# A change to a kernel

A Trainium2 kernel in raw Bass. Each change is traced through the code before it is run; then its result is given, and at the end why.

## The inputs

From the reference program:

~~~python
kernel_name = 'mk_decoder_postln_d1_seqx_r8_a140e9'
~~~

The reference program's inputs, by name, type and shape:

~~~text
x: float32 [32, 100, 128]
ctx_1024: float32 [32, 1444, 128]
L0_attn_W_r: float32 [128, 128]
L0_attn_b_r: float32 [128]
L0_attn_W_k: float32 [128, 128]
L0_attn_b_k: float32 [128]
L0_attn_W_v: float32 [128, 128]
L0_attn_b_v: float32 [128]
L0_attn_W_g: float32 [128, 128]
L0_attn_b_g: float32 [128]
L0_attn_W_o: float32 [128, 128]
L0_attn_b_o: float32 [128]
L0_attn_decay: float32 [16, 1, 1]
L0_attn_eta: float32 [16, 1, 1]
L0_attn_time_mix_r: float32 [1, 1, 128]
L0_attn_time_mix_k: float32 [1, 1, 128]
L0_attn_time_mix_v: float32 [1, 1, 128]
L0_attn_time_mix_g: float32 [1, 1, 128]
L0_attn_gn_weight: float32 [128]
L0_attn_gn_bias: float32 [128]
L0_xattn_Wq: float32 [128, 128]
L0_xattn_bq: float32 [128]
L0_xattn_Wk: float32 [128, 128]
L0_xattn_bk: float32 [128]
L0_xattn_Wv: float32 [128, 128]
L0_xattn_bv: float32 [128]
L0_xattn_Wo: float32 [128, 128]
L0_xattn_bo: float32 [128]
L0_ffn_gate_w: float32 [8, 128]
L0_ffn_gate_b: float32 [8]
L0_ffn_w1: float32 [8, 128, 128]
L0_ffn_b1: float32 [8, 128]
L0_ffn_w2: float32 [8, 128, 128]
L0_ffn_b2: float32 [8, 128]
L0_ffn_w3: float32 [8, 128, 128]
L0_ffn_b3: float32 [8, 128]
~~~

## The kernel

This version passes the check below. Parts that the changes do not touch are left out, as marked.

~~~python
from contextlib import ExitStack
import concourse.bass as bass
from concourse import mybir
F32 = mybir.dt.float32
BF16 = mybir.dt.bfloat16
I32 = mybir.dt.int32
U32 = mybir.dt.uint32
ALU = mybir.AluOpType
ACT = mybir.ActivationFunctionType
AX = mybir.AxisListType
RMAX = bass.bass_isa.ReduceOp.max
B, T, C = 32, 100, 128
H, D = 16, 8
S = 1444
E = 8
# ... lines 16 to 18 left out
Q4 = 4
NQ = H // Q4
KT = (S + 127) // 128
LAST = S - (KT - 1) * 128
VW = D + 1
ARENA = 42080
UC = 8 * T
KC = (482, 482, 480)
KV = 6
NU = KT * 2
SS = 3
# ... lines 30 to 47 stand in the diff
NCH = len(CHORES)
CHORE = {name: i for i, (_, name) in enumerate(CHORES)}
def rows_of(t):
    return LAST if t == KT - 1 else 128
def build(nc, xT, ctxT, Wrkvg, mix, WoT, vec_c, bias_t, dec_in, eta_in,
          Wq, Wk, Wv, Wxo, gate_wT, gate_b, dec_all_in, headsel_in, mask_in, w1, w2, w3, b12, b3, ident_in, iota_in, out):
    with ExitStack() as ctx:
        def sb(name, shape, dt=F32):
            return ctx.enter_context(nc.sbuf_tensor(name, shape, dt))
        def sem(name):
            return ctx.enter_context(nc.semaphore(name))
        v_d = nc.dram_tensor("v_d", (B, 128, KT * H * VW), F32).ap()
        k_d = nc.dram_tensor("k_d", (B, C, S), F32).ap()
        ident = sb("ident", [128, 128])
        iota = sb("iota", [128, E])
        mix_s = sb("mix_s", [C, 4])
        mixc_s = sb("mixc_s", [C, 4])
        wo_s = sb("wo_s", [C, C])
        wog = sb("wog", [C, C])
        vecc = sb("vecc", [C, 9])
        bo2 = sb("bo2", [C, 1])
        bias_s = sb("bias_s", [T, 2, C])
        dec = sb("dec", [128, Q4])
        root_eta = sb("root_eta", [128, Q4])
        wq_s = sb("wq_s", [C, C])
        wk_s = sb("wk_s", [C, C])
        wv_s = sb("wv_s", [C, C])
        wxo_s = sb("wxo_s", [C, C])
        gw_s = sb("gw_s", [C, E])
# ... lines 77 to 84 stand in the diff
        qabs = sb("qabs", [C, B])
        kabs = sb("kabs", [C, 2])
        kbound = sb("kbound", [C, B])
        top_bound = sb("top_bound", [H, 1])
        xo = sb("xo", [128, B * C])
        arena = sb("arena", [128, ARENA])
        def view(off, n, dt=F32, rows=128):
            v = arena[0:rows, off:off + n]
            if dt != F32:
                v = v.bitcast(dt)
            return v
        at = [0]
        def carve(n):
            o = at[0]
            at[0] += n
            assert at[0] <= ARENA, at[0]
            return o
        def per_batch(v):
            return v.rearrange("p (b n) -> p b n", b=G)
        rkv = view(carve((T + 1) * 96), (T + 1) * 96).rearrange("p (t n) -> p t n", n=96)
# ... lines 105 to 113 stand in the diff
        gT = xo[:, 0:T * B]
        x2in = xo[0:T, :].rearrange("p (b n) -> p b n", b=B)
        at[0] = stage2
        ctx_s = [view(carve(S), S) for _ in range(2)]
        kbuf = [view(carve(S), S) for _ in range(2)]
        vbuf = [view(carve(KT * H * VW), KT * H * VW).rearrange("p (k h n) -> p k h n", k=KT, h=H) for _ in range(2)]
        dk = view(carve((T + 1) * 32), (T + 1) * 32).rearrange("p (t n) -> p t n", n=32)
        kk = view(carve(T * Q4), T * Q4).rearrange("p (t h) -> p t h", h=Q4)
        over_kT = at[0]
        kT = [view(carve(S), S) for _ in range(2)]
        vst = [view(carve(KT * H * VW), KT * H * VW).rearrange("p (k n) -> p k n", k=KT) for _ in range(2)]
        qT = view(carve(B * T), B * T)
        qbd = [view(carve(Q4 * T), Q4 * T).rearrange("p (j t) -> p j t", j=Q4) for _ in range(2)]
        acc_s = view(carve(4 * T), 4 * T)
        rden = view(carve(H), H, rows=T)
        attn = view(carve(C), C, rows=T).rearrange("p (h d) -> p h d", h=H)
        attnT = view(carve(T), T)
        xTt = view(carve((T + 1) * B), (T + 1) * B)
        at[0] = over_kT
        wrkvg = view(carve(4 * C), 4 * C).rearrange("p (w n) -> p w n", w=4)
# ... lines 134 to 141 stand in the diff
        x1T = [view(carve(GT), GT) for _ in range(2)]
        bst = view(carve(64), 64)
        bns1 = [view(carve(32), 32) for _ in range(2)]
        assert at[0] <= over_wkv
        at[0] = 0
        dif = [view(carve(UC), UC) for _ in range(2)]
        rmax = view(carve(2 * UC), 2 * UC)
        amax = view(carve(2 * UC), 2 * UC)
        assert at[0] <= over_wkv
        pexp = [view(carve(UC), UC) for _ in range(NP)]
# ... lines 152 to 155 left out
        at[0] = stage2
# ... lines 157 to 163 left out
        ps = ctx.enter_context(nc.psum_tensor("ps", [128, 8, 512], F32))
        wrkvg_in = sem("wrkvg_in")
        consts_in = sem("consts_in")
# ... lines 167 to 170 left out
        evacuated = sem("evacuated")
        turned = sem("turned")
        sig_done = sem("sig_done")
        kv_squared = sem("kv_squared")
# ... lines 175 to 180 stand in the diff
        step_ss = sem("step_ss")
        step_n = sem("step_n")
# ... lines 183 to 189 stand in the diff
        v_out = [sem(f"v_out{i}") for i in range(2)]
        k_out = [sem(f"k_out{i}") for i in range(2)]
        v_in = [sem(f"v_in{i}") for i in range(2)]
        k_in = [sem(f"k_in{i}") for i in range(2)]
        clip_sig = sem("clip_sig")
        clip_flag = sem("clip_flag")
# ... lines 196 to 211 left out
        amax_ready = sem("amax_ready")
# ... lines 213 to 258 left out
        def passed(eng):
            eng.sem_inc(waits_passed, 1)
        def chained(eng, sm, base):
            n = [0]
            def link(ins):
                n[0] += 1
                ins.then_inc(sm, 1)
                eng.wait_ge(sm, base + n[0])
            return link, n
        N_STEP = 13
        @block.sync
        def _(sp):
            def load_ctx(b, u):
                sp.dma_start(ctx_s[u][:, :], ctxT[bass.ds(b, 1)].rearrange("o c n -> (o c) n")
                             ).then_inc(ctx_in[u], 16)
            for dst, src in ((wrkvg, Wrkvg), (mix_s[:], mix)):
# ... lines 275 to 282 stand in the diff
            load_ctx(0, 0)
            load_ctx(1, 1)
            def store_kv(b, u, nxt):
                sp.wait_ge(kv_posted, KV * (b + 1))
                passed(sp)
                load_ctx(nxt, u)
                sp.wait_ge(kv_copied, KV * (b + 1) + 3)
                passed(sp)
                sp.dma_start(v_d[bass.ds(b, 1)].rearrange("o p n -> (o p) n"),
                             vbuf[u].rearrange("p k h n -> p (k h n)")).then_inc(v_out[u], 16)
                sp.wait_ge(kv_copied, KV * (b + 2))
                passed(sp)
                sp.dma_start(k_d[bass.ds(b, 1)].rearrange("o p n -> (o p) n"), kbuf[u][:, :]).then_inc(k_out[u], 16)
            def load_k(b, u):
                sp.dma_start(kT[u][:, :], k_d[bass.ds(b, 1)].rearrange("o p n -> (o p) n")).then_inc(k_in[u], 16)
            def load_v(b, u):
                sp.dma_start(vst[u].rearrange("p k n -> p (k n)"),
                             v_d[bass.ds(b, 1)].rearrange("o p n -> (o p) n")).then_inc(v_in[u], 16)
# ... lines 301 to 305 left out
            sp.wait_ge(proj_done, NUN + NCK)
# ... lines 307 to 312 left out
            for dst, src in zip(wexp, (w1, w2, w3)):
                sp.dma_start(dst[:, :, :], src.rearrange("e d o -> d e o")).then_inc(experts_in, 16)
# ... lines 315 to 331 left out
            with sp.If(redo):
                sp.wait_ge(chore_taken, NCH * B)
                with sp.Fori(0, B) as b:
                    sp.wait_ge(g_taken, NCH * b + 1)
                    passed(sp)
                    sp.dma_start(kT[0][:, :], k_d[bass.ds(b, 1)].rearrange("o p n -> (o p) n")).then_inc(g_in, 16)
                    sp.dma_start(vst[0].rearrange("p k n -> p (k n)"),
                                 v_d[bass.ds(b, 1)].rearrange("o p n -> (o p) n")).then_inc(g_in, 16)
# ... lines 340 to 349 left out
        def _(pe):
            def project_kv(b, u):
                pe.wait_ge(ctx_in[u], 8 * (b - u) + 16)
                for i in range(3):
                    pe.wait_ge(kv_copied, KV * b + i + 1)
# ... lines 355 to 359 left out
                for i in range(3):
                    pe.wait_ge(kv_copied, KV * b + 3 + i + 1)
# ... lines 362 to 370 left out
                nc.tensor.matmul(o, w_prev[:, w, :], xTt[:, 32 * t0:32 * (t0 + n)], start=False, stop=True
                                 ).then_inc(proj_done, 1)
            pe.wait_ge(mixed_w, 2)
            for i, (w, c) in enumerate(UNITS):
# ... lines 375 to 381 stand in the diff
                project_kv(2 * i, 0)
                project_kv(2 * i + 1, 1)
            pe.wait_ge(kv_copied, KV * (B + 1))
            for i, (w, c) in enumerate(GUNITS):
                project(NUN + i, w, c)
            pe.wait_ge(evacuated, NUN + NCK)
            def output_projection(g, u):
                if g >= 2:
                    pe.wait_ge(og_ready, g - 1)
                nc.tensor.matmul(ps[:, u, 0:GT], wog[:], wkvT[:, g * GT:(g + 1) * GT], start=True, stop=True
# ... lines 392 to 413 left out
            pe.wait_ge(wog_ready, 1)
# ... lines 415 to 436 left out
            def scores(u, n):
                t, slot = n // 2, n % SS
                m = rows_of(t)
                for i in range(2):
                    lo = 32 * (2 * (n % 2) + i)
# ... lines 442 to 498 left out
            nc.tensor.matmul(ps[0:H, 0, 0:B], headsel[:], kbound[:, :], start=True, stop=True).then_inc(bound_posted, 1)
            take_chore(B - 1, "sums")
            pe.wait_ge(bound_taken, 1)
            nc.tensor.transpose(ps[0:1, 0, 64:64 + H], top_bound[:, :], ident[0:H, 0:H]).then_inc(bound_posted, 1)
# ... lines 503 to 597 left out
        def _(act):
            def evacuate(i, w, c):
                t0, n = CHUNKS[c]
                act.wait_ge(proj_done, i + 1)
                src = ps[:, i % NBK, 0:32 * n]
                if w == 3:
                    nc.scalar.activation(gT[:, 32 * t0:32 * (t0 + n)], src, ACT.Silu, bias=vecc[:, 5:6]
                                         ).then_inc(evacuated, 1)
                    return
                if i >= NEV:
# ... lines 608 to 639 stand in the diff
                    act.wait_ge(v_out[u], 8 * (b - u) + 16)
                if part == 3:
                    act.wait_ge(k_out[u], 8 * (b - u) + 16)
                if part < 3:
                    n = 4 if part < 2 else 3
                    last = nc.scalar.activation(vbuf[u][:, 4 * part:4 * part + n, :, 0:D],
                                                ps[:, part, 0:n * C].rearrange("p (k h d) -> p k h d", k=n, d=D), ACT.Copy)
                    if part == 2:
                        last = nc.scalar.activation(vbuf[u][0:LAST, KT - 1, :, 0:D],
                                                    ps[0:LAST, 2, 384:512].rearrange("p (h d) -> p h d", d=D), ACT.Copy)
                else:
                    o, w = sum(KC[:part - 3]), KC[part - 3]
                    last = nc.scalar.activation(kbuf[u][:, o:o + w], ps[:, part, 0:w], ACT.Identity, bias=vecc[:, 1:2])
                last.then_inc(kv_copied, 1)
            act.wait_ge(vbuf_set, 1)
# ... lines 655 to 660 stand in the diff
                                         ).then_inc(step_n, 1)
                with act.Fori(0, B // 2) as i:
                    for u in range(2):
                        for part in range(KV):
                            copy_kv(2 * i + u, u, part)
# ... lines 666 to 697 stand in the diff
            def x1T_copy(g, u):
                act.wait_ge(x1T_posted, g + 1)
                if g >= 2:
                    act.wait_ge(q_posted, g - 1)
                nc.scalar.activation(x1T[u][:, :], ps[:, 4 + u, 0:GT], ACT.Copy).then_inc(x1T_ready, 1)
            def x1_std(g):
                act.wait_ge(var_ready, g + 2)
                o = 32 * (g % 2)
                nc.scalar.activation(bst[0:T, o + 8:o + 12], bst[0:T, o:o + 8].rearrange("p (h n) -> p h n", n=2)[:, :, 1],
                                     ACT.Sqrt, bias=eps_s[0:T]).then_inc(std_ready, 1)
# ... lines 708 to 719 left out
            def exps(b):
                first = isinstance(b, int) and b == 0
                for n in range(NU):
# ... lines 723 to 726 left out
                    nc.scalar.activation(pexp[n % NP][0:m, :].rearrange("p (a n) -> p a n", a=2),
                                         ps[0:m, 2 * (n % SS):2 * (n % SS) + 2, 0:4 * T], ACT.Exp,
                                         scale=float(D) ** -0.5).then_inc(exp_done, 1)
# ... lines 730 to 736 left out
            with act.If(redo):
                with act.Fori(0, B) as b:
                    for n in range(NU):
# ... lines 740 to 743 left out
                        nc.scalar.activation(pexp[n % NP][0:m, :], dif[n % 2][0:m, :], ACT.Exp,
                                             scale=float(D) ** -0.5).then_inc(g_exp, 1)
            def std(o):
                nc.scalar.activation(sm3[:, o + 40:o + 44],
                                     sm3[:, o + 32:o + 40].rearrange("p (h n) -> p h n", n=2)[:, :, 1],
                                     ACT.Sqrt, bias=eps_s[0:T]).then_inc(std3, 1)
# ... lines 750 to 782 left out
        def _(pool):
            for u in range(2):
                last = nc.gpsimd.memset(vbuf[u][:, :, :, :], 1.0)
            last.then_inc(vbuf_set, 1)
# ... lines 787 to 803 stand in the diff
                with pool.Fori(0, B) as b:
                    pool.wait_ge(g_rmax, b + 1)
                    passed(pool)
                    nc.gpsimd.partition_all_reduce(amax[:, :], rmax[:, :], 128, RMAX).then_inc(amax_ready, 1)
                    pool.wait_ge(amax_ready, b + 2)
                    passed(pool)
        @block.vector
        def _(dve):
            V = nc.vector
# ... lines 813 to 826 stand in the diff
            V.tensor_tensor(w_now[:, :, :], wrkvg[:, :, :], mix_s[:].unsqueeze(2).broadcast_to([C, 4, C]),
                            ALU.mult).then_inc(mixed_w, 1)
            V.tensor_tensor(w_prev[:, :, :], wrkvg[:, :, :], mixc_s[:].unsqueeze(2).broadcast_to([C, 4, C]),
                            ALU.mult).then_inc(mixed_w, 1)
            def turn(i, w, c):
                t0, n = CHUNKS[c]
# ... lines 833 to 870 stand in the diff
            link(V.tensor_tensor(clip_test[:, 1, :], hd, hd, ALU.mult))
            link(V.tensor_scalar(clip_test[:, 2, :], clip_test[:, 1, :], -1.0, 1.0, ALU.mult, ALU.add))
            link(V.tensor_tensor(clip_test[:, 2, :], clip_test[:, 2, :], clip_test[:, 0, :], ALU.mult))
# ... lines 874 to 888 stand in the diff
                return v.unsqueeze(2).broadcast_to([128, 4, D, D])
            def over_j(v):
# ... lines 891 to 905 stand in the diff
                    link(V.tensor_tensor(pr4, st4[0], over_i(vec_of(rkv, t, 32)), ALU.mult))
                    link(V.tensor_reduce(pred, pr4, AX.X, ALU.add))
                    link(V.tensor_tensor(pred, pred, vec_of(rkv, t, 64), ALU.subtract))
                    link(V.tensor_tensor(sth, sth, head(dec[:]), ALU.mult))
                    link(V.tensor_tensor(up4, over_j(pred), over_i(vec_of(rkv, t, 32)), ALU.mult))
                    link(V.tensor_tensor(state[0][:, :], state[0][:, :], upd[:, :], ALU.subtract))
                    link(V.tensor_tensor(upd[:, :], state[0][:, :], state[0][:, :], ALU.mult))
                    link(V.tensor_reduce(small[:, 4:8], upd.rearrange("p (h n) -> p h n", h=4), AX.X, ALU.add))
                    dve.sem_inc(step_ss, 1)
                    dve.wait_ge(step_n, t + 1)
                    link(V.tensor_scalar_max(small[:, 12:16], small[:, 8:12], 1.0))
                    link(V.reciprocal(small[:, 0:4], small[:, 12:16]))
                    link(V.tensor_tensor(sth, sth, head(small[:, 0:4]), ALU.mult))
                    link(V.tensor_tensor(pr4, st4[0], over_i(vec_of(rkv, t, 0)), ALU.mult))
                    link(V.tensor_reduce(vec_of(wkv, t + 1, 0), pr4, AX.X, ALU.add))
# ... lines 921 to 961 stand in the diff
            link(last)
            for h in range(4):
                last = V.bn_aggr(small[:, 64 + 2 * h:66 + 2 * h], bns[:, h, :, :].rearrange("p c n -> p (c n)"))
# ... lines 965 to 968 left out
            link(V.reciprocal(small[:, 84:88], small[:, 80:84]))
            for h in range(4):
                w = wkv[:, 1:T + 1, 8 * h:8 * h + 8]
# ... lines 972 to 974 left out
            V.transpose(wkvT.rearrange("p (b t) -> p t b", b=B), wkv[:, 1:T + 1, :]).then_inc(wkv_ready, 1)
            base2 = n_pre + n[0]
            def gated(g, u):
# ... lines 978 to 980 left out
                V.scalar_tensor_tensor(og[u].rearrange("p (b t) -> p b t", b=G),
                                       ps[:, u, 0:GT].rearrange("p (b t) -> p b t", b=G), bo2[:],
                                       gT.rearrange("p (t b) -> p b t", b=B)[:, g * G:(g + 1) * G, :],
                                       ALU.add, ALU.mult).then_inc(og_ready, 1)
# ... lines 985 to 1002 left out
            def q_max(g):
                dve.wait_ge(q_ready, g + 1)
                V.tensor_reduce(qabs[:, g * G:(g + 1) * G], qT[:, g * GT:(g + 1) * GT].rearrange(
                    "p (b t) -> p b t", b=G), AX.X, ALU.max, apply_absolute_value=True).then_inc(qabs_ready, 1)
# ... lines 1007 to 1019 left out
            def score_bound(b, u, base):
                dve.wait_ge(k_in[u], 8 * (b - u) + 16)
                V.tensor_reduce(kabs[:, u:u + 1], kT[u][:, :], AX.X, ALU.max, apply_absolute_value=True
                                ).then_inc(chain, 1)
                dve.wait_ge(chain, base + 1)
# ... lines 1025 to 1083 left out
            V.tensor_reduce(top_bound[:, :], ps[0:H, 0, 0:B], AX.X, ALU.max).then_inc(bound_taken, 1)
# ... lines 1085 to 1098 left out
            with dve.If(redo):
                with dve.Fori(0, B) as b:
                    spread_q(b, 0).then_inc(g_qbd, 1)
                    for n in range(NU):
                        un, m = n % 2, rows_of(n // 2)
                        dve.wait_ge(g_score1, NU * b + n + 1)
                        src = ps[0:m, 2 * (n % SS):2 * (n % SS) + 2, 0:4 * T]
                        dst = rmax[0:m, un * UC:(un + 1) * UC].rearrange("p (a n) -> p a n", a=2)
                        if n < 2:
                            V.tensor_copy(dst, src).then_inc(g_read, 1)
                        else:
                            dve.wait_ge(g_read, NU * b + n - 1)
                            V.tensor_tensor(dst, src, dst, ALU.max).then_inc(g_read, 1)
                    dve.wait_ge(g_read, NU * (b + 1))
                    dve.sem_inc(g_rmax, 1)
                    dve.wait_ge(amax_ready, b + 2)
                    for n in range(NU):
# ... lines 1116 to 1119 left out
                        V.tensor_tensor(dif[un][0:m, :].rearrange("p (a n) -> p a n", a=2),
                                        ps[0:m, 2 * (n % SS):2 * (n % SS) + 2, 0:4 * T],
                                        amax[0:m, un * UC:(un + 1) * UC].rearrange("p (a n) -> p a n", a=2),
                                        ALU.subtract).then_inc(g_dif, 1)
# ... lines 1124 to 1146 left out
            def wide(v, n):
                return v.unsqueeze(2).broadcast_to([T, G, n])
            def prepare(link, g, u, part, done):
                def src(b):
# ... lines 1151 to 1153 left out
                elif part == 1:
                    normalise(link, src, x2[u], PRE, done).then_inc(x2_ready, 1)
# ... lines 1156 to 1165 left out
                elif part == 4:
# ... lines 1167 to 1188 left out
                    V.tensor_tensor(cw[u][:, :, :], cw[u][:, :, :], oh[:, :, :], ALU.add).then_inc(cw_ready, 1)
# ... lines 1190 to 1228 left out
            for freed in (h1_ready, h3_used, h3_posted):
                dve.sem_inc(freed, 2)
# ... lines 1231 to 1244 left out
def kernel(**inputs):
# ... lines 1246 to 1249 left out
    A, X, F = "L0_attn_", "L0_xattn_", "L0_ffn_"
    def wide(v, n):
        return np.ascontiguousarray(np.broadcast_to(v, (n,) + v.shape))
# ... lines 1253 to 1255 left out
    arrays = {
        "xT": np.ascontiguousarray(a["x"].transpose(2, 1, 0)).reshape(C, T * B),
        "ctxT": np.ascontiguousarray(a["ctx_1024"].transpose(0, 2, 1)),
        "Wrkvg": np.stack([a[A + "W_" + c].T for c in "rkvg"], 1),
        "mix": tm,
        "WoT": np.ascontiguousarray(a[A + "W_o"].T),
        "vec_c": np.stack([a[X + "bq"], a[X + "bk"], *(a[A + "b_" + c] for c in "rkvg"),
                           a[A + "gn_weight"], a[A + "gn_bias"], a[A + "b_o"]], 1),
        "bias_t": wide(np.stack([a[X + "bv"][by_head], a[X + "bo"]]), T),
        "dec_in": np.repeat(a[A + "decay"].reshape(NQ, Q4), B, 0),
        "eta_in": np.repeat(a[A + "eta"].reshape(NQ, Q4), B, 0),
# ... lines 1267 to 1273 stand in the diff
        "b12": np.ascontiguousarray(np.stack([a[F + "b1"], a[F + "b2"]]).transpose(2, 0, 1)),
        "b3": a[F + "b3"],
        "ident_in": np.eye(128, dtype=np.float32),
        "iota_in": wide(np.arange(E, dtype=np.float32), 128),
# ... lines 1278 to 1285 left out
~~~

## The check

Each version is built for the chip and then run in the instruction-level simulator with its race detector on. The run must end, and the outputs must be finite and agree with the reference within bounds. A version can fail by a data race, a semaphore race, a deadlock, NaN or inf, wrong values, a read of memory that it has not written, or a refusal by the build. The simulator fills memory that was never written with NaN and refuses most reads of bytes that still belong to an earlier tile.

## Change 1, to the kernel above

~~~diff
--- before.py
+++ after.py
@@ -30,18 +30,23 @@
 NP = 6
 MAXN = (D ** 0.5) * 2.0
 SCORE_BOUND = 64.0
-UNROLL = 4
 STEPS = 6
 CW = 16
 CHUNKS = tuple((t, min(CW, T - t)) for t in range(0, T, CW))
 NCK = len(CHUNKS)
-UNITS = (*((w, c) for c in range(NCK) for w in (1, 2)), *((0, c) for c in range(NCK)))
+SPANS = ((0, 1), (1, 3), (3, NCK))
+UNITS = tuple(u for lo, hi in SPANS for u in (*((w, c) for c in range(lo, hi) for w in (1, 2)),
+                                              *((0, c) for c in range(lo, hi))))
+FIRST = tuple(3 * lo for lo, _ in SPANS)
+KV_UP_TO = tuple(3 * lo + 2 * (hi - lo) for lo, hi in SPANS)
+ROWS = tuple((CW * lo, min(CW * hi, T)) for lo, hi in SPANS)
+NSP = len(SPANS)
+RING = 8
+DEC_MIN = 0.75
 NUN = len(UNITS)
 GUNITS = tuple((3, c) for c in range(NCK))
 XPARTS = ((0, 16), (16, 48), (48, 80), (80, T))
 XPART_OF = (0, 1, 1, 2, 2, 3, 3)
-HALF = 3
-HT = HALF * CW
 NEV = 4
 NBK = 6
 CHORES = ((5, "sums"), (7, "attn"), (9, "out"))
@@ -77,8 +82,9 @@
         gb_s = sb("gb_s", [T, E])
         eps_s = sb("eps_s", [128, 1])
         x1 = sb("x1", [T, B, C])
-        dec_all = sb("dec_all", [1, 2, H])
-        clip_test = sb("clip_test", [1, 4, H])
+        dec_all = sb("dec_all", [128, 2, H])
+        clip_test = sb("clip_test", [128, 4, H])
+        dec_eff = sb("dec_eff", [128, Q4])
         flags = sb("flags", [1, 4], I32)
         headsel = sb("headsel", [C, H])
         headmask = sb("headmask", [C, Q4])
@@ -105,9 +111,6 @@
         over_wkv = at[0]
         wkv = view(carve((T + 1) * 32), (T + 1) * 32).rearrange("p (t n) -> p t n", n=32)
         state = [view(carve(256), 256) for _ in range(2)]
-        decayed = view(carve(256), 256)
-        prod = [view(carve(320), 320).rearrange("p (h i j) -> p h i j", h=4, i=D) for _ in range(2)]
-        upd = view(carve(256), 256)
         rprod = view(carve(256), 256)
         small = view(carve(128), 128)
         stage2 = at[0]
@@ -134,8 +137,17 @@
         w_now = view(carve(4 * C), 4 * C).rearrange("p (w n) -> p w n", w=4)
         w_prev = view(carve(4 * C), 4 * C).rearrange("p (w n) -> p w n", w=4)
         ev = [view(carve(CW * 32), CW * 32) for _ in range(NEV)]
-        sq = view(carve((T - HT) * 64), (T - HT) * 64)
-        nrm = view(carve((T - HT) * 8), (T - HT) * 8)
+        assert at[0] <= over_kT + 2 * S + 2 * KT * H * VW
+        at[0] = over_kT + 2 * S + 2 * KT * H * VW
+        ring = at[0]
+        prod = [view(carve(320), 320).rearrange("p (h i j) -> p h i j", h=4, i=D) for _ in range(RING)]
+        pw = view(carve((T + 1) * Q4), (T + 1) * Q4).rearrange("p (t h) -> p t h", h=Q4)
+        pwi = view(carve((T + 1) * Q4), (T + 1) * Q4).rearrange("p (t h) -> p t h", h=Q4)
+        nrm = view(carve(T * 8), T * 8)
+        fk = view(carve((T - CW * SPANS[-1][0]) * Q4), (T - CW * SPANS[-1][0]) * Q4)
+        sq = xo[:, 0:(T - CW * SPANS[-1][0]) * 64]
+        prods = view(ring, RING * 320).rearrange("p (r n j) -> p r n j", r=RING, j=D + 2)
+        g_upd = prod[1].rearrange("p h i j -> p (h i j)")[:, 0:256]
         at[0] = 0
         wkvT = view(carve(T * B), T * B)
         og = [view(carve(GT), GT) for _ in range(2)]
@@ -175,6 +187,8 @@
         norm2_ready = sem("norm2_ready")
         norm_ready = sem("norm_ready")
         normed = sem("normed")
+        early_in = sem("early_in")
+        kk_done = sem("kk_done")
         gnb_posted = sem("gnb_posted")
         wog_ready = sem("wog_ready")
         chain = sem("chain")
@@ -183,7 +197,7 @@
         recur = sem("recur")
         act_recur = sem("act_recur")
         rprod_ready = sem("rprod_ready")
-        dk_ready = sem("dk_ready")
+        r_scaled = sem("r_scaled")
         vbuf_set = sem("vbuf_set")
         kv_posted = sem("kv_posted")
         kv_copied = sem("kv_copied")
@@ -275,8 +289,10 @@
                 sp.dma_start(dst, src).then_inc(wrkvg_in, 16)
             for i, (lo, hi) in enumerate(XPARTS):
                 sp.dma_start(xTt[:, 32 * (lo + 1):32 * (hi + 1)], xT[:, 32 * lo:32 * hi]).then_inc(xT_in[i], 16)
-            for dst, src in ((vecc, vec_c), (dec, dec_in), (root_eta, eta_in), (dec_all, dec_all_in),
-                             (ident, ident_in), (iota, iota_in), (wo_s, WoT), (bias_s, bias_t),
+                if i == 0:
+                    for dst, src in ((vecc, vec_c), (dec, dec_in), (root_eta, eta_in), (dec_all, dec_all_in)):
+                        sp.dma_start(dst[:], src).then_inc(early_in, 16)
+            for dst, src in ((ident, ident_in), (iota, iota_in), (wo_s, WoT), (bias_s, bias_t),
                              (wq_s, Wq), (wk_s, Wk), (wv_s, Wv), (wxo_s, Wxo), (gw_s, gate_wT),
                              (gb_s, gate_b), (headsel, headsel_in), (headmask, mask_in)):
                 sp.dma_start(dst[:], src).then_inc(consts_in, 16)
@@ -375,7 +391,8 @@
                 if w == 1:
                     pe.wait_ge(xT_in[XPART_OF[c]], 16)
                 project(i, w, c)
-            pe.wait_ge(consts_in, 16 * 16)
+            pe.wait_ge(consts_in, 16 * 12)
+            pe.wait_ge(early_in, 16 * 4)
             nc.tensor.matmul(ps[:, 7, 0:1], wo_s[:], vecc[:, 7:8], start=True, stop=True).then_inc(gnb_posted, 1)
             pe.wait_ge(evacuated, NUN)
             with pe.Fori(0, B // 2) as i:
@@ -608,32 +625,31 @@
                     act.wait_ge(turned, i - NEV + 1)
                 nc.scalar.activation(ev[i % NEV][:, 0:32 * n], src, ACT.Identity if w else ACT.Sigmoid,
                                      bias=vecc[:, 2 + w:3 + w]).then_inc(evacuated, 1)
-            def square(half):
-                lo, hi = ((0, HT), (HT, T))[half]
-                if half:
-                    act.wait_ge(norm2_ready, 1)
-                act.wait_ge(turned, (2 * HALF, 2 * NCK)[half])
+            def square(k, after):
+                lo, hi = ROWS[k]
+                act.wait_ge(turned, KV_UP_TO[k])
+                if k:
+                    act.wait_ge(norm2_ready, k)
+                    if after:
+                        act.wait_ge(kk_done, k)
                 nc.scalar.activation(sq[:, 0:64 * (hi - lo)].rearrange("p (t n) -> p t n", n=64),
                                      rkv[:, lo:hi, 32:96], ACT.Square).then_inc(kv_squared, 1)
-            def root(half):
-                n = 8 * (HT, T - HT)[half]
-                act.wait_ge(norm2_ready, half + 1)
-                nc.scalar.activation(nrm[:, 0:n], nrm[:, 0:n], ACT.Sqrt).then_inc(norm_ready, 1)
-            act.wait_ge(consts_in, 16 * 16)
+            def root(k):
+                lo, hi = ROWS[k]
+                act.wait_ge(norm2_ready, k + 1)
+                nc.scalar.activation(nrm[:, 8 * lo:8 * hi], nrm[:, 8 * lo:8 * hi], ACT.Sqrt).then_inc(norm_ready, 1)
+            act.wait_ge(early_in, 16 * 4)
+            nc.scalar.activation(dec_all[:], dec_all[:], ACT.Sigmoid).then_inc(clip_sig, 1)
             nc.scalar.activation(dec[:], dec[:], ACT.Sigmoid).then_inc(sig_done, 1)
             nc.scalar.activation(root_eta[:], root_eta[:], ACT.Sigmoid).then_inc(sig_done, 1)
-            nc.scalar.activation(dec_all[:], dec_all[:], ACT.Sigmoid).then_inc(clip_sig, 1)
-            act.wait_ge(sig_done, 2)
-            nc.scalar.activation(root_eta[:], root_eta[:], ACT.Sqrt).then_inc(sig_done, 1)
-            for i, (w, c) in enumerate(UNITS):
-                evacuate(i, w, c)
-                if i == 2 * HALF + 1:
-                    square(0)
-                if i == 2 * HALF + 4:
-                    root(0)
-                if i == 2 * NCK - 1:
-                    square(1)
-                    root(1)
+            def span(k, after=True):
+                for i in range(FIRST[k], FIRST[k] + 3 * (SPANS[k][1] - SPANS[k][0])):
+                    evacuate(i, *UNITS[i])
+                square(k, after)
+                if k == 0:
+                    act.wait_ge(sig_done, 2)
+                    nc.scalar.activation(root_eta[:], root_eta[:], ACT.Sqrt).then_inc(sig_done, 1)
+                root(k)
             def copy_kv(b, u, part):
                 act.wait_ge(kv_posted, KV * b + part + 1)
                 if part == 0:
@@ -655,6 +671,8 @@
             act.wait_ge(clip_flag, 1)
             may_clip = act.value_load(flags[0:1, 0:1], min_val=0, max_val=1)
             with act.If(may_clip):
+                for k in range(NSP):
+                    span(k, False)
                 with act.Fori(0, T) as t:
                     act.wait_ge(step_ss, t + 1)
                     nc.scalar.activation(small[:, 8:12], small[:, 4:8], ACT.Sqrt, scale=1.0 / MAXN ** 2
@@ -666,32 +684,27 @@
                 for i, (w, c) in enumerate(GUNITS):
                     evacuate(NUN + i, w, c)
             with act.Else():
-                def minus_v(t, u):
-                    nc.scalar.activation(prod[u][:, :, :, D], rkv[:, bass.ds(t, 1), 64:96].rearrange(
-                        "p o (h d) -> p (o h) d", d=D), ACT.Copy, scale=-1.0).then_inc(act_recur, 1)
-                act.wait_ge(recur, 1)
-                for h in range(Q4):
-                    last = nc.scalar.activation(dk[:, :, D * h:D * h + D], rkv[:, :, 32 + D * h:32 + D * h + D],
-                                                ACT.Copy, scale=dec[:, h:h + 1])
-                last.then_inc(dk_ready, 1)
-                def decay(t, u):
-                    act.wait_ge(recur, t * STEPS + 1)
-                    for h in range(Q4):
-                        last = nc.scalar.activation(decayed[:, 64 * h:64 * h + 64],
-                                                    state[u][:, 64 * h:64 * h + 64], ACT.Copy,
-                                                    scale=dec[:, h:h + 1])
-                    last.then_inc(act_recur, 1)
-                    minus_v(t + 1, u)
-                assert 3 * B <= T and T % 2 == 0
-                with act.Fori(0, B // 2) as i:
-                    for k in range(6):
-                        decay(6 * i + k, k % 2)
-                        for j in range(2 * k, 2 * k + 2):
-                            copy_kv(2 * i + j // KV, j // KV, j % KV)
-                for t in range(3 * B, T):
-                    decay(t, t % 2)
-                    for i in range(2 * (t - 3 * B), min(2 * (t - 3 * B) + 2, NCK)):
-                        evacuate(NUN + i, *GUNITS[i])
+                def minus_v(m):
+                    act.wait_ge(normed, 1 + sum(4 * m + 4 >= hi for _, hi in ROWS[:-1]))
+                    if m >= 2:
+                        act.wait_ge(recur, STEPS * (4 * m - 4))
+                    dst = prods[:, 4 * (m % 2):4 * (m % 2) + 4, :, D]
+                    nc.scalar.activation(dst, rkv[:, 4 * m + 1:4 * m + 5, 64:96], ACT.Copy, scale=-1.0
+                                         ).then_inc(act_recur, 1)
+                span(0)
+                span(1)
+                minus_v(0)
+                minus_v(1)
+                span(2)
+                minus_v(2)
+                parts = [(b, part) for b in range(B) for part in range(KV)]
+                ahead = T // 4 - 3
+                for m in range(ahead):
+                    minus_v(m + 3)
+                    for b, part in parts[len(parts) * m // ahead:len(parts) * (m + 1) // ahead]:
+                        copy_kv(b, b % 2, part)
+                for i, (w, c) in enumerate(GUNITS):
+                    evacuate(NUN + i, w, c)
             act.wait_ge(var_ready, 1)
             nc.scalar.activation(small[:, 80:84], small[:, 64:72].rearrange("p (h n) -> p h n", n=2)[:, :, 1],
                                  ACT.Sqrt, bias=eps_s[:]).then_inc(std_ready, 1)
@@ -787,17 +800,26 @@
             pool.wait_ge(clip_flag, 1)
             may_clip = pool.value_load(flags[0:1, 0:1], min_val=0, max_val=1)
             with pool.If(may_clip):
-                pool.sem_inc(rprod_ready, 1)
+                pool.sem_inc(rprod_ready, T)
             with pool.Else():
-                with pool.Fori(0, T // UNROLL) as i:
-                    for k in range(UNROLL):
-                        t, u = UNROLL * i + k, k % 2
-                        pool.wait_ge(recur, (t + 1) * STEPS + 1)
-                        nc.gpsimd.tensor_tensor(
-                            rprod.rearrange("p (h i j) -> p h i j", h=4, i=D),
-                            state[1 - u].rearrange("p (h i j) -> p h i j", h=4, i=D),
-                            rkv[:, bass.ds(t, 1), 0:32].rearrange("p o (h d) -> p (o h) d", d=D).unsqueeze(
-                                2).broadcast_to([128, 4, D, D]), ALU.mult).then_inc(rprod_ready, 1)
+                def scale_r(m):
+                    pool.wait_ge(turned, UNITS.index((0, 4 * m // CW)) + 1)
+                    r4 = rkv[:, 4 * m:4 * m + 4, 0:32].rearrange("p t (h d) -> p t h d", d=D)
+                    nc.gpsimd.tensor_tensor(r4, r4, pw[:, 4 * m + 1:4 * m + 5, :].unsqueeze(3).broadcast_to(
+                        [128, 4, Q4, D]), ALU.mult).then_inc(r_scaled, 1)
+                pool.wait_ge(normed, 1)
+                scale_r(0)
+                for t in range(1, T + 1):
+                    pool.wait_ge(recur, STEPS * t + 2 if t < T else STEPS * (T - 1) + 5)
+                    if t % 4 == 1:
+                        pool.wait_ge(r_scaled, t // 4 + 1)
+                    nc.gpsimd.tensor_tensor(
+                        rprod.rearrange("p (h i j) -> p h i j", h=4, i=D),
+                        state[t % 2].rearrange("p (h i j) -> p h i j", h=4, i=D),
+                        rkv[:, t - 1, 0:32].rearrange("p (h d) -> p h d", d=D).unsqueeze(2).broadcast_to(
+                            [128, 4, D, D]), ALU.mult).then_inc(rprod_ready, 1)
+                    if t % 4 == 2 and t + 2 < T:
+                        scale_r((t + 2) // 4)
             pool.wait_ge(flag_ready, 1)
             redo = pool.value_load(flags[0:1, 1:2], min_val=0, max_val=1)
             with pool.If(redo):
@@ -813,14 +835,14 @@
             dve.sem_inc(kv_copied, KV)
             for stored in (*v_out, *k_out, *out_stored):
                 dve.sem_inc(stored, 16)
-            for freed in (amax_ready, rprod_ready):
-                dve.sem_inc(freed, 1)
+            dve.sem_inc(amax_ready, 1)
             dve.sem_inc(g_taken, 1)
             link, n = chained(dve, chain, 0)
             link(V.memset(xTt[:, 0:B], 0.0))
             link(V.memset(eps_s[:], 1e-5))
             link(V.memset(rkv[:, T:T + 1, :], 0.0))
-            link(V.memset(rprod[:, :], 0.0))
+            link(V.memset(dk[:, T, :], 0.0))
+            link(V.memset(pw[:, 0, :], 1.0))
             link(V.memset(state[0][:, :], 0.0))
             dve.wait_ge(wrkvg_in, 16 * 2)
             link(V.tensor_scalar(mixc_s[:], mix_s[:], -1.0, 1.0, ALU.mult, ALU.add))
@@ -833,38 +855,39 @@
                 dve.wait_ge(evacuated, i + 1)
                 V.transpose(rkv[:, t0:t0 + n, 32 * w:32 * w + 32],
                             ev[i % NEV][:, 0:32 * n].rearrange("p (t n) -> p t n", n=32)).then_inc(turned, 1)
-            def sum_squares(half):
-                n = (HT, T - HT)[half]
-                dve.wait_ge(kv_squared, half + 1)
-                if half:
-                    dve.wait_ge(normed, 1)
-                V.tensor_reduce(nrm[:, 0:8 * n], sq[:, 0:64 * n].rearrange("p (t d) -> p t d", d=D), AX.X, ALU.add
-                                ).then_inc(norm2_ready, 1)
-            def norm(half):
-                lo, hi = ((0, HT), (HT, T))[half]
+            def sum_squares(k):
+                lo, hi = ROWS[k]
+                dve.wait_ge(kv_squared, k + 1)
+                V.tensor_reduce(nrm[:, 8 * lo:8 * hi], sq[:, 0:64 * (hi - lo)].rearrange("p (t d) -> p t d", d=D),
+                                AX.X, ALU.add).then_inc(norm2_ready, 1)
+            def norm(link, k):
+                lo, hi = ROWS[k]
                 n = hi - lo
-                dve.wait_ge(norm_ready, half + 1)
-                nv = nrm[:, 0:8 * n]
+                dve.wait_ge(norm_ready, k + 1)
+                nv = nrm[:, 8 * lo:8 * hi]
                 link(V.tensor_scalar_max(nv, nv, 1e-12))
                 link(V.reciprocal(nv, nv))
                 nv2 = nv.rearrange("p (t h) -> p t h", h=Q4)
+                nv8 = nv.rearrange("p (t h) -> p t h", h=8)
                 dve.wait_ge(sig_done, 3)
                 link(V.tensor_tensor(nv2, nv2, root_eta[:].unsqueeze(1).broadcast_to([128, 2 * n, Q4]), ALU.mult))
-                dve.wait_ge(turned, (2 * HALF, 2 * NCK)[half])
+                f = fk[:, 0:Q4 * n].rearrange("p (t h) -> p t h", h=Q4)
+                link(V.tensor_tensor(f, nv8[:, :, 0:Q4], pw[:, lo:hi, :], ALU.mult))
+                link(V.tensor_tensor(nv8[:, :, 0:Q4], nv8[:, :, 0:Q4], pwi[:, lo + 1:hi + 1, :], ALU.mult))
+                dve.wait_ge(turned, KV_UP_TO[k])
+                link(V.tensor_tensor(dk[:, lo:hi, :].rearrange("p t (h d) -> p t h d", d=D),
+                                     rkv[:, lo:hi, 32:64].rearrange("p t (h d) -> p t h d", d=D),
+                                     f.unsqueeze(3).broadcast_to([128, n, Q4, D]), ALU.mult))
                 kv = rkv[:, lo:hi, 32:96].rearrange("p t (h d) -> p t h d", d=D)
-                V.tensor_tensor(kv, kv, nv.rearrange("p (t h) -> p t h", h=8).unsqueeze(3).broadcast_to([128, n, 8, D]),
-                                ALU.mult).then_inc(normed, 1)
-            for i, (w, c) in enumerate(UNITS):
-                turn(i, w, c)
-                if i == 2 * HALF + 3:
-                    sum_squares(0)
-                if i == 2 * HALF + 5:
-                    norm(0)
-                if i == 2 * NCK - 1:
-                    sum_squares(1)
-                if i == 2 * NCK + 1:
-                    norm(1)
-            dve.wait_ge(consts_in, 16 * 16)
+                V.tensor_tensor(kv, kv, nv8.unsqueeze(3).broadcast_to([128, n, 8, D]), ALU.mult).then_inc(normed, 1)
+            def neighbours(link, k):
+                a, b = max(ROWS[k][0] - 1, 0), ROWS[k][1] - (k < NSP - 1)
+                n = b - a
+                dve.wait_ge(normed, k + 1)
+                tmp = sq[:, 0:32 * n].rearrange("p (t n) -> p t n", n=32)
+                link(V.tensor_tensor(tmp, rkv[:, a:b, 32:64], dk[:, a + 1:b + 1, :], ALU.mult))
+                V.tensor_reduce(kk[:, a:b, :], tmp.rearrange("p t (h d) -> p t h d", d=D), AX.X, ALU.add
+                                ).then_inc(kk_done, 1)
             dve.wait_ge(clip_sig, 1)
             hd, he = dec_all[:, 0, :], dec_all[:, 1, :]
             link(V.scalar_tensor_tensor(clip_test[:, 0, :], hd, 2.0, he, ALU.mult, ALU.subtract))
@@ -874,15 +897,24 @@
             link(V.tensor_tensor(clip_test[:, 1, :], clip_test[:, 1, :], he, ALU.mult))
             link(V.scalar_tensor_tensor(clip_test[:, 3, :], clip_test[:, 2, :], 28.0, clip_test[:, 1, :], ALU.mult,
                                         ALU.subtract))
+            link(V.tensor_scalar(clip_test[:, 2, :], hd, -DEC_MIN, None, ALU.add))
+            link(V.tensor_tensor(clip_test[:, 3, :], clip_test[:, 3, :], clip_test[:, 2, :], ALU.min))
             link(V.tensor_reduce(clip_test[:, 0, 0:1], clip_test[:, 3, :], AX.X, ALU.min))
-            V.tensor_scalar(flags[0:1, 0:1], clip_test[:, 0, 0:1], 0.0, None, ALU.is_lt).then_inc(clip_flag, 1)
-            dve.wait_ge(gnb_posted, 1)
-            link(V.tensor_tensor(bo2[:], ps[:, 7, 0:1], vecc[:, 8:9], ALU.add))
-            V.tensor_scalar(wog[:], wo_s[:], vecc[:, 6:7], None, ALU.mult).then_inc(wog_ready, 1)
+            V.tensor_scalar(flags[0:1, 0:1], clip_test[0:1, 0, 0:1], 0.0, None, ALU.is_lt).then_inc(clip_flag, 1)
+            link(V.tensor_scalar(clip_test[:, 1, 0:1], clip_test[:, 0, 0:1], 0.0, None, ALU.is_ge))
+            dve.wait_ge(sig_done, 1)
+            link(V.tensor_scalar(dec_eff[:], dec[:], -1.0, clip_test[:, 1, 0:1], ALU.add, ALU.mult))
+            link(V.tensor_scalar(pw[:, 1, :], dec_eff[:], 1.0, None, ALU.add))
+            m = 1
+            while m < T:
+                w = min(m, T - m)
+                link(V.tensor_tensor(pw[:, m + 1:m + 1 + w, :], pw[:, 1:1 + w, :],
+                                     pw[:, m:m + 1, :].broadcast_to([128, w, Q4]), ALU.mult))
+                m *= 2
+            link(V.reciprocal(pwi[:, :, :], pw[:, :, :]))
             n_pre = n[0]
-            n_bound, n_sums = 2, 2
-            dve.wait_ge(normed, 2)
-            dve.wait_ge(turned, NUN)
+            n_span = 6
+            assert NSP == 3
             def vec_of(tile, t, o):
                 return tile[:, bass.ds(t, 1), o:o + 32].rearrange("p o (h d) -> p (o h) d", d=D)
             def over_i(v):
@@ -891,15 +923,28 @@
                 return v.unsqueeze(3).broadcast_to([128, 4, D, D])
             def head(v):
                 return v.unsqueeze(2).broadcast_to([128, 4, D * D])
+            err = ps[:, 6, 256:288].rearrange("p (h i) -> p h i", h=4)
             st4 = [x.rearrange("p (h i j) -> p h i j", h=4, i=D) for x in state]
             sth = state[0].rearrange("p (h n) -> p h n", h=4)
-            up4 = upd.rearrange("p (h i j) -> p h i j", h=4, i=D)
             pred = small[:, 16:48].rearrange("p (h i) -> p h i", h=4)
-            dve.sem_inc(recur, 1)
             dve.wait_ge(clip_flag, 1)
             may_clip = dve.value_load(flags[0:1, 0:1], min_val=0, max_val=1)
             with dve.If(may_clip):
-                dve.sem_inc(chain, 2)
+                link, n = chained(dve, chain, n_pre)
+                for k in range(NSP):
+                    for i in range(FIRST[k], KV_UP_TO[k]):
+                        turn(i, *UNITS[i])
+                    for i in range(KV_UP_TO[k], FIRST[k] + 3 * (SPANS[k][1] - SPANS[k][0])):
+                        turn(i, *UNITS[i])
+                    sum_squares(k)
+                    norm(link, k)
+                assert n[0] == NSP * n_span
+                dve.sem_inc(chain, NSP)
+                dve.wait_ge(normed, NSP)
+                dve.wait_ge(turned, NUN)
+                dve.sem_inc(recur, 1)
+                upd = g_upd
+                up4 = upd.rearrange("p (h i j) -> p h i j", h=4, i=D)
                 pr4 = prod[0][:, :, :, 0:D]
                 with dve.Fori(0, T) as t:
                     link, n = chained(dve, recur, t * N_STEP + 1)
@@ -921,41 +966,69 @@
                     assert n[0] == N_STEP, n
             with dve.Else():
                 link, n = chained(dve, chain, n_pre)
-                link(V.tensor_tensor(wkv[:, 0:T, :], rkv[:, 0:T, 32:64], rkv[:, 1:T + 1, 32:64], ALU.mult))
-                link(V.tensor_reduce(kk[:, :, :], wkv[:, 0:T, :].rearrange("p t (h d) -> p t h d", d=D), AX.X,
-                                     ALU.add))
-                V.tensor_scalar(pred, vec_of(rkv, 0, 64), -1.0, None, ALU.mult).then_inc(recur, 1)
-                dve.wait_ge(dk_ready, 1)
+                upd = ps[:, 6, 0:256]
+                up4 = upd.rearrange("p (h i j) -> p h i j", h=4, i=D)
                 def read_out(t):
-                    return V.tensor_reduce(vec_of(wkv, t, 0), rprod.rearrange("p (h i j) -> p h i j", h=4, i=D),
-                                           AX.X, ALU.add).then_inc(recur, 1)
-                with dve.Fori(0, T // UNROLL) as i:
-                    for k in range(UNROLL):
-                        t, u = UNROLL * i + k, k % 2
-                        at_step = t * STEPS + 2
-                        dve.wait_ge(recur, at_step - 1)
-                        V.tensor_tensor(prod[u][:, :, :, 0:D], st4[u], over_i(vec_of(dk, t + 1, 0)),
-                                        ALU.mult).then_inc(recur, 1)
-                        dve.wait_ge(recur, at_step)
-                        V.tensor_tensor(up4, over_j(pred), over_i(vec_of(rkv, t, 32)), ALU.mult).then_inc(recur, 1)
-                        V.scalar_tensor_tensor(prod[u][:, :, :, D + 1], pred, -1.0,
-                                               kk[:, bass.ds(t, 1), :].rearrange("p o h -> p (o h)").unsqueeze(
-                                                   2).broadcast_to([128, 4, D]), ALU.mult, ALU.mult
-                                               ).then_inc(recur, 1)
-                        dve.wait_ge(rprod_ready, t + 1)
+                    dve.wait_ge(rprod_ready, t)
+                    V.tensor_reduce(wkv[:, t, :].rearrange("p (h d) -> p h d", d=D),
+                                    rprod.rearrange("p (h i j) -> p h i j", h=4, i=D), AX.X, ALU.add
+                                    ).then_inc(recur, 1)
+                def at(tile, t, o):
+                    return tile[:, t, o:o + 32].rearrange("p (h d) -> p h d", d=D)
+                def step(t):
+                    u, p, base = t % 2, prod[t % RING], STEPS * t + 2 - (t > 0)
+                    dve.wait_ge(recur, base - 1 - (t > 1))
+                    V.tensor_tensor(p[:, :, :, 0:D], st4[u], over_i(at(dk, t + 1, 0)), ALU.mult).then_inc(recur, 1)
+                    dve.wait_ge(recur, base - (t > 1))
+                    V.tensor_tensor(up4, over_j(err), over_i(at(rkv, t, 32)), ALU.mult).then_inc(recur, 1)
+                    V.scalar_tensor_tensor(p[:, :, :, D + 1], err, -1.0, kk[:, t, :].unsqueeze(2).broadcast_to(
+                        [128, 4, D]), ALU.mult, ALU.mult).then_inc(recur, 1)
+                    dve.wait_ge(recur, base + 2)
+                    V.tensor_tensor(state[1 - u][:, :], state[u][:, :], upd, ALU.subtract).then_inc(recur, 1)
+                    dve.wait_ge(act_recur, t // 4 + 1)
+                    dve.wait_ge(recur, base + 3)
+                    V.tensor_reduce(err, p[:, :, :, :], AX.X, ALU.add).then_inc(recur, 1)
+                    if t:
                         read_out(t)
-                        dve.wait_ge(act_recur, 2 * t + 1)
-                        dve.wait_ge(recur, at_step + 2)
-                        V.tensor_tensor(state[1 - u][:, :], decayed[:, :], upd[:, :], ALU.subtract).then_inc(recur, 1)
-                        dve.wait_ge(act_recur, 2 * t + 2)
-                        dve.wait_ge(recur, at_step + 3)
-                        V.tensor_reduce(pred, prod[u][:, :, :, :], AX.X, ALU.add).then_inc(recur, 1)
-                dve.wait_ge(rprod_ready, T + 1)
+                def turns(lo, hi):
+                    for i in range(lo, hi):
+                        turn(i, *UNITS[i])
+                def kk_of(k):
+                    neighbours(link, k)
+                    dve.wait_ge(kk_done, k + 1)
+                turns(0, 3)
+                sum_squares(0)
+                turns(3, 5)
+                norm(link, 0)
+                turns(5, 9)
+                kk_of(0)
+                sum_squares(1)
+                dve.sem_inc(recur, 1)
+                V.tensor_scalar(err, at(rkv, 0, 64), -1.0, None, ALU.mult).then_inc(recur, 1)
+                step(0)
+                step(1)
+                norm(link, 1)
+                kk_of(1)
+                turns(9, 11)
+                for t in range(2, 7):
+                    step(t)
+                    turns(2 * t + 7, 2 * t + 9)
+                sum_squares(2)
+                step(7)
+                step(8)
+                norm(link, 2)
+                kk_of(2)
+                for t in range(9, T):
+                    step(t)
                 read_out(T)
-                dve.wait_ge(recur, T * STEPS + 3)
-            n_pre += 2
+                assert n[0] == NSP * (n_span + 1)
+                dve.wait_ge(recur, T * STEPS + 2)
+            n_pre += NSP * (n_span + 1)
+            dve.wait_ge(gnb_posted, 1)
             link, n = chained(dve, chain, n_pre)
-            bns = upd[:, 0:48].rearrange("p (h c n) -> p h c n", h=4, c=2)
+            link(V.tensor_tensor(bo2[:], ps[:, 7, 0:1], vecc[:, 8:9], ALU.add))
+            V.tensor_scalar(wog[:], wo_s[:], vecc[:, 6:7], None, ALU.mult).then_inc(wog_ready, 1)
+            bns = rprod[:, 0:48].rearrange("p (h c n) -> p h c n", h=4, c=2)
             for h in range(4):
                 for c in range(2):
                     last = V.bn_stats(bns[:, h, c, :], wkv[:, 50 * c + 1:50 * c + 51, 8 * h:8 * h + 8])
@@ -1267,7 +1340,7 @@
         "Wq": a[X + "Wq"], "Wk": a[X + "Wk"], "Wv": a[X + "Wv"], "Wxo": a[X + "Wo"][by_head],
         "gate_wT": np.ascontiguousarray(a[F + "gate_w"].T),
         "gate_b": wide(a[F + "gate_b"], T),
-        "dec_all_in": np.stack([a[A + "decay"].reshape(H), a[A + "eta"].reshape(H)])[None],
+        "dec_all_in": wide(np.stack([a[A + "decay"].reshape(H), a[A + "eta"].reshape(H)]), 128),
         "headsel_in": np.repeat(np.eye(H, dtype=np.float32), D, 0),
         "mask_in": (np.arange(C)[:, None] % 32 // D == np.arange(4)).astype(np.float32),
         "w1": a[F + "w1"], "w2": a[F + "w2"], "w3": a[F + "w3"],
~~~

### Trace

1. Hunks in order.
 - Constants: UNROLL, HALF and HT go. SPANS=((0,1),(1,3),(3,7)), so FIRST=(0,3,9), KV_UP_TO=(2,7,17), ROWS=(0,16),(16,48),(48,100).
 - `dec_all` and `clip_test` grow to 128 partitions; `dec_eff` is new.
 - Arena: `decayed`, `upd` and the old `prod` go. An eight-slot ring, `pw`, `pwi`, `nrm` and `fk` are placed over the `qT` area; `sq` moves into `xo`.
 - Semaphores: `early_in`, `kk_done`, `r_scaled` arrive; `dk_ready` goes.
 - SP: four loads move to `early_in`.
 - PE waits 12 consts plus 4 early.
 - ACT: `square`, `root`, `span`, batched `minus_v`, unrolled `copy_kv`.
 - Pool: `scale_r` and products for t=1..T.
 - DVE: new init, norms, `neighbours`, powers of decay, both branches, `err`/`upd` in PSUM bank 6, `bns` in `rprod`.
 - Host: `dec_all_in` is widened.

2. Space. The ring starts where `qT` starts: 2560+404+404+800+208=4376 words. `qT` 3200, `qbd` 800, `acc_s` 400, `rden` 16, `attn` 128, `attnT` 100 put `xTt` 4644 words in. Does the ring reach live `xTt`? No, 4376<4644. `sq` needs 52*64=3328 of the 4096 words of `xo`, and `neighbours(2)` uses 53*32=1696. `dec_eff` adds 16 bytes per partition.

3. `gT` shares `xo` with `sq`. On ACT the GUNITS follow `minus_v(24)`, which waits recur 6*92=552. The last use of `sq` is `kk_of(2)`, before `step(9)` in DVE order and waited through `kk_done`. Closed. On the clip path, ACT has passed `norm2_ready` 3 before the GUNITS.

4. Loads. The remaining consts tuple has 12 members: ident, iota, wo, bias, wq, wk, wv, wxo, gw, gb, headsel, headmask. The waits ask for 16*12 and 16*4, both full totals. DVE loses its consts wait; it now waits `gnb_posted`, which PE raises after both waits, before `bo2` and `wog`. ACT reads `vecc` after `early_in`.

5. Clip test. ACT sigmoids `dec_all` and raises `clip_sig`. DVE links each dependent operation, writes the flag from partition 0 and keeps the same decision in all partitions. `dec_eff=(dec-1)*ok`, and `pw[1]` adds 1. Doubling: m=1 writes row 2; m=2 rows 3..4; m=64 has w=36 and writes rows 65..100. Row 0 is memset to 1, so `reciprocal` reads only written rows. Could `pwi` overflow? The linear path requires decay >= 0.75, and 0.75^100 is about 3e-13, finite both ways; the clip path has pw=1.

6. Algebra. With S'=S/pw, S'[t+1]=S'[t]-err*k/pw[t+1]. `f` uses `pw[lo:hi]` for `dk`, and k is multiplied by `pwi[lo+1:hi+1]`. The next error is S'[t].dk[t+1]-err*kk[t]-v[t+1], with kk[t]=k'[t].dk[t+1]; these are the ring's ten columns. `scale_r` multiplies r rows 4m.. by pw rows 4m+1... The `neighbours` ranges are 0..15, 15..47 and 47..100, without a gap; `dk[:, T]` is memset 0.

7. Counts on `recur`. The sequencer increment and the first `err` make 2; step 0 adds 5, giving 7. Step 0: product 3, upd 4, column 5, state 6, reduce 7. Step 1 has base 7, waits 6 (state) and 7 (err), and ends at 13. Step 2 has base 13 and waits 11, the state write of step 1, then 12, its reduce. In general for t>=1: product 6t+2, upd 6t+3, column 6t+4, state 6t+5, reduce 6t+6, read-out 6t+7. Step 99 ends at 601 and `read_out(100)` makes 602=T*6+2. The subtract waits 6t+3 and the reduce 6t+4, so `upd` and the old `err` are safe.

8. Does Pool overwrite `rprod` before it is read? Pool for t waits 6t+2; `read_out(t-1)` is increment 6t+1. Closed. For t=100 it waits 599=6*99+5, the last state write. `state[t%2]` is rewritten in step t+1, after step t's `read_out` waited `rprod_ready` t. Pool waits the product at step t, which stands ahead of that read-out, so there is no cycle. `scale_r` runs for m=0..24 (last at t=94), and `r_scaled` at t=97 asks 25. Turned waits: chunk 0 needs 3, chunk 1 needs 8, chunk 3 needs 18, matching unit indices 2, 7, 17.

9. Ring and ACT. `minus_v(m)` fills slots 4(m%2).. from rows 4m+1..4m+4. For m=2 it waits 24, the reduce of step 3; for m=24 it waits 552, the reduce of step 91, the last old user. Rows crossing into a span: m=3 reads row 16 and waits normed 2; m=11 reads row 48 and waits 3. m=24 reads row 100, memset 0. There are 25 calls, and step 99 asks 25.

10. Interlock between ACT and DVE. ACT `root(0)` needs `sum_squares(0)`, after turns 0..2. `square(1)` needs turned 7 and kk_done 1; DVE turns 5..8 and runs `kk_of(0)` first. `root(1)` needs `sum_squares(1)`, before `step(0)`. Step 0 needs `minus_v(0)`, after `root(1)`. In span 2, unit 13 needs turned 10 and DVE has turned 11; steps 2..6 turn 11..20 and need only act_recur 2. `sum_squares(2)` precedes step 7. Step 8 needs `minus_v(2)`, after `root(2)`, with recur 24 passed. `norm(2)` follows. No circle is found. On the clip path every turn of a span comes before its sum, and `span(k, False)` drops the kk wait.

11. Chain totals. `norm` links six: max, reciprocal, root_eta, f, nv8, dk. Clip path: 18+3=21. Linear path: 3*7=21 through `neighbours`. `n_pre` rises by 21, and `bo2` links once more afterwards.

12. PSUM and engines. Until the recurrence ends, bank 6 columns 0:256 and 256:288 are used by DVE alone; unit projections use banks 0..5, KV copies 0..5, and the bias matmul bank 7. Each new DVE operation has at most one tensor input in PSUM and writes a 4-byte dtype, as the Trainium skill's PSUM page requires. In the recurrence Pool touches only `rprod`, `state`, `rkv` and `pw`, all SBUF. Its in-place scaling stays in each core's own partitions.

13. Same-engine visibility on DVE: the Vector engine page warns that the drain does not make a dependent read safe. The in-place `kv` multiply is followed by `dve.wait_ge(normed, k + 1)`, and `kk` by `kk_done`. `wkv` read-outs are covered by the wait for 602.

14. Removed names `n_bound, n_sums`, and the smaller `stage2` (by 1152 words), may matter in omitted lines; those lines are not printed and nothing is inferred from them.

15. Weighing. No printed line shows a fault. The riskiest new access is Pool's reuse of the single `rprod` and alternating `state` buffers, closed by `STEPS * t + 2` and `dve.wait_ge(rprod_ready, t)`. The forecast is a pass, with the omitted users of removed names as the remaining risk.

Verdict before the run: it passes the check (chance of passing: 80 in 100).

### Result

The version failed with a data race.

~~~text
RaceCondition: Single-core race (core 0)
WRITE(arena) without proper synchronization with prior op READ(arena) which is DVE instruction #681, but this WRITE is only synchronized with DVE instructions through #679.
Prior Instruction I-6119 : DVE TensorReduce wait:S[rprod_ready]>=99 out=[dt.float32@arena_set+12864:[[42080, 128], [1, 32]]] in=[dt.float32@arena_set+13440:[[42080, 128], [8, 32], [1, 8]]] op=AluOpType.add axis=AxisListType.X  update:S[recur]++1
Current Instruction I-4503 :  PL TensorTensor wait:S[recur]>=599 out=[dt.float32@arena_set+13440:[[42080, 128], [1, 256]]] in=[dt.float32@arena_set+12928:[[42080, 128], [1, 256]], dt.float32@arena_set+9504:[[42080, 128], [8, 4], [0, 8], [1, 8]]] op=AluOpType.mult  update:S[rprod_ready]++1
~~~

## Trying a fix

The message is complete. The prior read is `read_out(99)`: its output offset 12864 is `wkv` row 99 (9696+32*99), and it waits `rprod_ready` 99. The current write is Pool's product for t=100, into the same `rprod` at 13440, after `recur` 599. Recounting step 99: product 596, `upd` 597, column 598, state 599, reduce 600, `read_out(99)` 601. Thus 599 orders the write after the new state, DVE #679, but not after the read-out, #681. Step 8 checked the rule 6t+2 against 6t+1 and did not apply it to the exception `STEPS * (T - 1) + 5`, which change 1 added. A repair must make the last product wait for 601; a second buffer would cost space for one product only. Earlier t wait 6t+2, past the read-out at 6t+1.

~~~diff
--- before.py
+++ after.py
@@ -811,5 +811,5 @@
                 scale_r(0)
                 for t in range(1, T + 1):
-                    pool.wait_ge(recur, STEPS * t + 2 if t < T else STEPS * (T - 1) + 5)
+                    pool.wait_ge(recur, STEPS * t + 2 if t < T else STEPS * T + 1)
                     if t % 4 == 1:
                         pool.wait_ge(r_scaled, t // 4 + 1)
~~~

The last product now waits 601, the increment of `read_out(99)`, and so also follows the state write at 599. No circle arises: `read_out(99)` needs only `rprod_ready` 99, and `read_out(100)` raises 602 after the product for t=100. Totals and space stay as they were. The run had reached the last recurrence step, so most of the new code has been exercised; the risk left is a fault in the later, partly omitted stages, or values outside the bounds. Chance of passing: 86 in 100.

The patched version passed the check.

The run confirms that waiting for 601 closes the reported race, and no later stage failed; the patched version was not run on a chip. It cures the fault and gives up only the overlap of Pool's last product with the reduce 600; its overlap with `read_out(99)` was the race itself. The try's "A repair must make the last product wait for 601" is too strict: a second buffer, which it names itself, would also do.

## Why change 1 failed

The rule comes from the code and the message: a write needs an order after the earlier read of the same bytes. Seeing the new state does not give that order when the read-out comes later than the state write on DVE.

Before the change one wait gave both. With `at_step = t * STEPS + 2`, the old `read_out(t)` was increment 6t+6 and the state write 6t+7, and Pool waited `(t + 1) * STEPS + 1`, which is 6t+7. The change moved the read-out behind the `err` reduce, so the last trip's wait for the state lost the cover of `rprod`.

A chip would be exposed too (not run): the Trainium skill's overview says engines run in parallel and synchronise only through semaphores. Pool could overwrite `rprod` while the reduce and then `read_out(99)` are pending, giving a wrong `wkv[:, 99, :]`.

The trace in hindsight. Step 8 went wrong. Its `rprod` question was tested with "Pool for t waits 6t+2" and marked "Closed"; the exceptional trip was then judged only for the state: "For t=100 it waits 599=6*99+5, the last state write." Step 7 already had the number to compare it with: "Step 99 ends at 601", which is `read_out(99)`, since `step` ends with `if t:` and `read_out(t)`.

Step 15 repeated the error by naming `STEPS * t + 2` as the line that closes the riskiest access, although the conditional in that line does not use it for t=T. Its sentence "No printed line shows a fault" is false for the same reason: that conditional is printed.

The recount of the `recur` values in steps 7 and 9 and of the chain totals in step 11 holds. Step 14's omitted lines had no part in this failure.

To carry over. Where a wait has a special value for the last trip, compare that value with every obligation of the guarded instruction, among them the write it must see and the last read of the buffer it overwrites.
